# A change to a kernel

A Trainium2 kernel in Tile for eight cores. Each change is traced through the code before it is run; then its result is given, and at the end why.

## The inputs

From the reference program:

~~~python
kernel_name = 'mk_macaron_d1_jaxref_r8_4e8ae1'
~~~

The reference program's inputs, by name, type and shape, before any split over the cores:

~~~text
L0_attn_x: bfloat16 [4, 512, 128]
L0_attn_in_proj_w: bfloat16 [512, 128]
L0_attn_conv_w: bfloat16 [256, 1, 4]
L0_attn_conv_b: bfloat16 [256]
L0_attn_x_proj_w: bfloat16 [40, 256]
L0_attn_dt_proj_w: bfloat16 [256, 8]
L0_attn_dt_proj_b: bfloat16 [256]
L0_attn_A_log: bfloat16 [256, 16]
L0_attn_D: bfloat16 [256]
L0_attn_out_proj_w: bfloat16 [128, 256]
L0_ffn_gate_w: bfloat16 [8, 128]
L0_ffn_w1: bfloat16 [8, 512, 128]
L0_ffn_w2: bfloat16 [8, 128, 512]
L0_ffn_w3: bfloat16 [8, 512, 128]
~~~

## The kernel

This version passes the check below.

~~~python
from itertools import zip_longest
from concourse import mybir
import concourse.bass as bass
F32 = mybir.dt.float32
BF = mybir.dt.bfloat16
I32 = mybir.dt.int32
U32 = mybir.dt.uint32
AF = mybir.ActivationFunctionType
OP = mybir.AluOpType
AX = mybir.AxisListType
ET = mybir.EngineType
ALL8 = [list(range(8))]
def input_shard_spec():
    return {
        "L0_attn_x": (("core_a", "core_b"), "hbm", None),
        "L0_attn_A_log": ("hbm", None),
        "L0_attn_dt_proj_w": ("hbm", None),
        "L0_attn_dt_proj_b": ("hbm",),
        "L0_attn_D": ("hbm",),
    }
def weave(*gens):
    for _ in zip_longest(*gens):
        pass
def run(gen):
    for _ in gen:
        pass
def kernel(tc, ins, outs):
    nc = tc.nc
    ins = {k: v[(slice(None),) * len(v.shape)] for k, v in ins.items()}
    with tc.sbuf_pool(name="w", bufs=1) as wp, tc.sbuf_pool(name="a", bufs=1) as ap, \
            tc.sbuf_pool(name="d", bufs=3) as dp, tc.psum_pool(name="ps", bufs=1) as ps:
        with tc.manual_schedule(engines={ET.PE, ET.Activation, ET.DVE, ET.SP}):
            body(tc, nc, ins, outs, wp, ap, dp, ps)
def body(tc, nc, ins, outs, wp, ap, dp, ps):
    V, S, G, T = nc.vector, nc.scalar, nc.gpsimd, nc.tensor
    def pbank(tag="h", bufs=4, dt=F32, shape=(128, 512)):
        return ps.tile(list(shape), dt, name="ps_" + tag, tag=tag, bufs=bufs)
    def mbank(dt=F32, shape=(128, 512)):
        return pbank(tag="m", bufs=1, dt=dt, shape=shape)
    def ybank(shape=(128, 512)):
        return pbank(tag="y", bufs=1, shape=shape)
    def abank(shape=(128, 512)):
        return pbank(tag="acc", bufs=2, shape=shape)
    pool_ops = []
    def abank_bf(shape):
        return pbank(tag="acc", bufs=2, dt=BF, shape=shape)
    x_bf = ap.tile([128, 2, 128], BF, name="x_bf")
    gw = wp.tile([8, 128], BF, name="gw")
    w1T = wp.tile([128, 1, 4096], BF, name="w1T")
    w3T = wp.tile([128, 1, 4096], BF, name="w3T")
    w2T = wp.tile([128, 4, 1024], BF, name="w2T")
    w1f = ins["L0_ffn_w1"].rearrange("e f h -> (e f) h")
    w3f = ins["L0_ffn_w3"].rearrange("e f h -> (e f) h")
    w2f = ins["L0_ffn_w2"].rearrange("e h f -> (e h) f")
    alog = wp.tile([128, 16], BF, name="alog")
    ipn = wp.tile([128, 4, 128], BF, name="ipn")
    opn = wp.tile([128, 256], BF, name="opn")
    xpn = wp.tile([32, 256], BF, name="xpn")
    xp8 = wp.tile([8, 256], BF, name="xp8")
    dtw = wp.tile([128, 8], BF, name="dtw")
    cw = wp.tile([128, 2, 4], BF, name="cw")
    vec = wp.tile([128, 4], BF, name="vec")
    def ld1(dst, src, a, b):
        nc.sync.dma_start_transpose(out=dst[:, :, a * 512:b * 512], in_=src[a * 512:b * 512])
    def ld2(a, b):
        nc.sync.dma_start_transpose(out=w2T[:, :, a * 128:b * 128], in_=w2f[a * 128:b * 128])
    nc.sync.dma_start(out=x_bf[:], in_=ins["L0_attn_x"].rearrange("b (j p) c -> p (b j) c", p=128))
    nc.scalar.dma_start(out=ipn[:], in_=ins["L0_attn_in_proj_w"].rearrange("(c p) h -> p c h", p=128))
    nc.scalar.dma_start(out=cw[:], in_=ins["L0_attn_conv_w"].rearrange("(c p) o k -> p c (o k)", p=128))
    nc.scalar.dma_start(out=gw[:], in_=ins["L0_ffn_gate_w"])
    ld1(w1T, w1f, 0, 2)
    nc.scalar.dma_start(out=alog[:], in_=ins["L0_attn_A_log"])
    ld1(w3T, w3f, 0, 2)
    ld2(0, 2)
    nc.sync.dma_start(out=dtw[:], in_=ins["L0_attn_dt_proj_w"])
    nc.sync.dma_start(out=xpn[:], in_=ins["L0_attn_x_proj_w"][8:40])
    nc.sync.dma_start(out=xp8[:], in_=ins["L0_attn_x_proj_w"][0:8])
    ld1(w1T, w1f, 2, 5)
    ld1(w3T, w3f, 2, 5)
    ld2(2, 5)
    nc.sync.dma_start(out=opn[:], in_=ins["L0_attn_out_proj_w"])
    nc.sync.dma_start(out=vec[:, 0:2], in_=ins["L0_attn_conv_b"].rearrange("(c p) -> p c", p=128))
    ld1(w1T, w1f, 5, 8)
    ld1(w3T, w3f, 5, 8)
    nc.sync.dma_start(out=vec[:, 2:3], in_=ins["L0_attn_dt_proj_b"].rearrange("(p o) -> p o", o=1))
    nc.sync.dma_start(out=vec[:, 3:4], in_=ins["L0_attn_D"].rearrange("(p o) -> p o", o=1))
    ld2(5, 8)
    S.preload_act_table_set("natural_log_exp_and_others")
    eps_t = wp.tile([128, 1], F32, name="eps_t")
    V.memset(eps_t[:], 1e-5)
    ones = wp.tile([128, 1], BF, name="ones")
    V.memset(ones[:], 1.0)
    onesf = wp.tile([128, 1], F32, name="onesf")
    V.memset(onesf[:], 1.0)
    xin = ap.tile([128, 515], BF, name="xin")
    V.memset(xin[:, 0:3], 0.0)
    pid_v = V.partition_id()
    b2 = V.snap((pid_v // 2) * 2)
    half = V.snap(pid_v % 2)
    oth = V.snap(1 - half)
    vhs = (half, oth)
    idb = wp.tile([128, 128], BF, name="idb")
    idf = wp.tile([128, 128], F32, name="idf")
    G.affine_select(out=idf[:], in_=onesf[:].broadcast_to([128, 128]), compare_op=OP.is_equal, fill=0.0, base=0,
                    pattern=[[-1, 128]], channel_multiplier=1)
    V.tensor_copy(idb[:], idf[:])
    iota8 = wp.tile([128, 8], F32, name="iota8")
    G.iota(iota8[:], pattern=[[1, 8]], base=0, channel_multiplier=0, allow_small_or_imprecise_dtypes=True)
    def g_stats(xt, js, mv):
        st = dp.tile([128, 2, 6], F32, name="st", tag="st")
        for j in js:
            V.bn_stats(st[:, j, :], xt[:, j, :])
        yield
        for j in js:
            V.bn_aggr(mv[:, j, :], st[:, j, :])
        yield
    def g_rstd_dve(mv, r, js):
        jl = slice(js[0], js[-1] + 1)
        n = len(js)
        v = dp.tile([128, n, 1], F32, name="v", tag="v")
        V.tensor_scalar(v[:], mv[:, jl, 1:2], 1e-5, None, OP.add)
        yield
        yb = dp.tile([128, n, 1], I32, name="yb", tag="yb")
        V.tensor_scalar(yb[:], v[:].bitcast(I32), 1, None, OP.logical_shift_right)
        yield
        yi = dp.tile([128, n, 1], I32, name="yi", tag="yi")
        V.tensor_scalar(yi[:], yb[:], -1.0, 1597463007.0, OP.mult, OP.add)
        yield
        y = yi[:].bitcast(F32)
        for it in range(2):
            t1 = dp.tile([128, n, 1], F32, name="t1", tag="t1")
            V.scalar_tensor_tensor(t1[:], y, -0.5, y, OP.mult, OP.mult)
            yield
            t2 = dp.tile([128, n, 1], F32, name="t2", tag="t2")
            V.tensor_tensor(t2[:], t1[:], v[:], OP.mult)
            yield
            yn = r[:, jl, :] if it == 1 else dp.tile([128, n, 1], F32, name="yn", tag="yn")[:]
            V.scalar_tensor_tensor(yn, t2[:], 1.5, y, OP.add, OP.mult)
            y = yn
            yield
    def rstd_act(mv, r, js):
        jl = slice(js[0], js[-1] + 1)
        lv = dp.tile([128, len(js), 1], F32, name="lv", tag="lv")
        S.activation(lv[:], mv[:, jl, 1:2], AF.Ln, bias=eps_t[:])
        S.activation(r[:, jl, :], lv[:], AF.Exp, scale=-0.5)
    def apply_ln(out, xt, mv, r, j):
        V.tensor_scalar(out[:, j, :], xt[:, j, :], mv[:, j, 0:1], r[:, j, :], OP.subtract, OP.mult)
    class F:
        pass
    def ffn_state():
        f = F()
        f.mv = ap.tile([128, 2, 2], F32, name="mv", tag="mv", bufs=2)
        f.r = ap.tile([128, 2, 1], F32, name="r", tag="r", bufs=2)
        f.xn = ap.tile([128, 2, 128], F32, name="xn", tag="xn", bufs=2)
        f.xnT = ap.tile([128, 2, 128], BF, name="xnT", tag="xnT", bufs=2)
        f.xnTf = ap.tile([128, 2, 128], F32, name="xnTf", tag="xnTf", bufs=2)
        f.wt = ap.tile([128, 2, 8], F32, name="wt", tag="wt", bufs=2)
        return f
    def transp(f, js):
        jl = slice(js[0], js[-1] + 1)
        pt = mbank(shape=(128, len(js), 128))
        for k, j in enumerate(js):
            T.transpose(pt[:, k, :], f.xn[:, j, :], idf[:])
        S.copy(f.xnT[:, jl, :], pt[:])
        V.tensor_copy(f.xnTf[:, jl, :], pt[:])
    def g_gate(f, js):
        n = len(js)
        jl = slice(js[0], js[-1] + 1)
        sp = mbank(shape=(128, n, 8))
        for k, j in enumerate(js):
            T.matmul(sp[:, k, :], f.xnTf[:, j, :], gT[:], start=True, stop=True)
        def tl(name, shape, dt=F32):
            return dp.tile([128] + list(shape), dt, name=name, tag="g_" + name, bufs=2)
        s = tl("s", (n, 8))
        V.tensor_copy(s[:], sp[:])
        yield
        top = tl("top", (n, 8))
        idx = tl("idx", (n, 8), U32)
        for k in range(n):
            V.max(top[:, k, :], s[:, k, :])
        yield
        for k in range(n):
            V.max_index(idx[:, k, :], top[:, k, :], s[:, k, :])
        SH = [128, n, 2, 8]
        tk = top[:, :, 0:2].unsqueeze(3).broadcast_to(SH)
        d = tl("d", (n, 2, 8))
        V.tensor_tensor(d[:], tk, top[:].unsqueeze(2).broadcast_to(SH), OP.subtract)
        yield
        ab = tl("ab", (n, 8))
        V.scalar_tensor_tensor(ab[:], top[:], -1.0, top[:], OP.mult, OP.max)
        th = tl("th", (n, 2, 8))
        S.activation(th[:], d[:], AF.Tanh, scale=0.5)
        yield
        idxf = tl("idxf", (n, 2))
        V.tensor_copy(idxf[:], idx[:, :, 0:2])
        fac = tl("fac", (n, 2, 8))
        V.tensor_tensor(fac[:], tk, ab[:].unsqueeze(2).broadcast_to(SH), OP.max)
        yield
        oh = tl("oh", (n, 2, 8))
        V.tensor_tensor(oh[:], iota8[:].unsqueeze(1).unsqueeze(1).broadcast_to(SH),
                        idxf[:].unsqueeze(3).broadcast_to(SH), OP.is_equal)
        keep = tl("keep", (n, 2, 8))
        V.scalar_tensor_tensor(keep[:], fac[:], 0.02, d[:], OP.mult, OP.is_ge)
        yield
        den = tl("den", (n, 2, 8))
        V.tensor_scalar(den[:], th[:], 1.0, -0.5, OP.add, OP.mult)
        V.memset(keep[:, :, 1, 0:1], 0.0)
        yield
        V.reciprocal(den[:], den[:])
        num = tl("num", (n, 2, 8))
        V.scalar_tensor_tensor(num[:], th[:], 1.0, keep[:], OP.subtract, OP.mult)
        yield
        ee = tl("ee", (n, 2, 8))
        V.tensor_tensor(ee[:], num[:], den[:], OP.mult)
        yield
        ssum = tl("ssum", (n, 2))
        V.tensor_reduce(ssum[:], ee[:], AX.X, OP.add)
        yield
        V.reciprocal(ssum[:], ssum[:])
        yield
        wk = tl("wk", (n, 2, 8))
        V.tensor_tensor(wk[:], oh[:], ssum[:].unsqueeze(3).broadcast_to(SH), OP.mult)
        yield
        V.tensor_tensor(f.wt[:, jl, :], wk[:, :, 0, :], wk[:, :, 1, :], OP.add)
        yield
    def unit_h1(f, e, j):
        h1 = pbank()
        for c in range(4):
            T.matmul(h1[:, c * 128:(c + 1) * 128], w1T[:, 0, e * 512 + c * 128:e * 512 + (c + 1) * 128],
                     f.xnT[:, j, :], start=True, stop=True)
        s1 = ap.tile([128, 512], BF, name="s1", tag="s1", bufs=16)
        S.activation(s1[:], h1[:], AF.Silu)
        return s1
    def unit_h3(e, rhs, s1, on_pool):
        h3 = pbank()
        for c in range(4):
            T.matmul(h3[:, c * 128:(c + 1) * 128], w3T[:, 0, e * 512 + c * 128:e * 512 + (c + 1) * 128],
                     rhs, start=True, stop=True)
        hh = ap.tile([128, 512], BF, name="hh", tag="hh", bufs=8)
        if on_pool:
            t3 = dp.tile([128, 512], BF, name="t3", tag="t3")
            S.copy(t3[:], h3[:])
            pool_ops.append(G.tensor_tensor(hh[:], t3[:], s1[:], OP.mult))
        else:
            V.tensor_tensor(hh[:], h3[:], s1[:], OP.mult)
        return hh
    def unit_y(e, hh, y, start, stop):
        for c in range(4):
            T.matmul(y, hh[:, c * 128:(c + 1) * 128], w2T[:, c, e * 128:(e + 1) * 128],
                     start=start and c == 0, stop=stop and c == 3)
    def warm(src, n):
        wpst = ybank()
        for _ in range(n):
            T.matmul(wpst[:], idb[:], src, start=True, stop=True)
    idb4 = idb[:].unsqueeze(1).broadcast_to([128, 4, 128])
    vecf = wp.tile([128, 4], F32, name="vecf")
    cwo = wp.tile([128, 2, 4], F32, name="cwo")
    wcn = wp.tile([128, 2, 4, 128], BF, name="wcn")
    ipz = wp.tile([128, 1, 128], BF, name="ipz")
    wc = wp.tile([128, 2, 4, 128], BF, name="wc")
    wz = wp.tile([128, 128], BF, name="wz")
    opT = wp.tile([128, 2, 128], BF, name="opT")
    xpT = wp.tile([128, 2, 32], BF, name="xpT")
    wB = wp.tile([128, 2, 8, 16], BF, name="wB")
    wC = wp.tile([128, 2, 8, 16], BF, name="wC")
    dtwT = wp.tile([8, 128], BF, name="dtwT")
    wdt = wp.tile([128, 2, 128], BF, name="wdt")
    dD = wp.tile([128, 128], BF, name="dD")
    def g_prep1():
        V.tensor_copy(ipz[:], ipn[:, bass.ds(half + 2, 1), :])
        for c in range(2):
            V.tensor_copy(cwo[:, c:c + 1, :], cw[:, bass.ds(vhs[c], 1), :])
        yield
        for c in range(2):
            for k in range(4):
                V.tensor_scalar(wcn[:, c:c + 1, k, :], ipn[:, bass.ds(vhs[c], 1), :], cwo[:, c, k:k + 1], None, OP.mult)
                if k % 2:
                    yield
    def prep_wc():
        tp = abank_bf((128, 8, 128))
        for c in range(2):
            for k in range(4):
                T.transpose(tp[:, c * 4 + k], wcn[:, c, k, :], idb[:])
        S.copy(wc[:].rearrange("p c k f -> p (c k f)"), tp[:].rearrange("p a f -> p (a f)"))
    def g_prep2():
        tp = abank_bf((128, 512))
        T.transpose(tp[:, 0:128], ipz[:, 0, :], idb[:])
        T.transpose(tp[:8, 128:256], dtw[:], idb[:])
        for c in range(2):
            T.transpose(tp[:, 256 + c * 32:288 + c * 32], xpn[:, c * 128:(c + 1) * 128], idb[:32, :32])
        V.tensor_copy(wz[:], tp[:, 0:128])
        V.tensor_copy(dtwT[:], tp[:8, 128:256])
        yield
        V.tensor_copy(xpT[:].rearrange("p c f -> p (c f)"), tp[:, 256:320])
        wps2 = abank((128, 2, 128))
        for c in range(2):
            T.matmul(wps2[:, c, :], xp8[:, c * 128:(c + 1) * 128], dtwT[:], start=True, stop=True)
        for c in range(2):
            V.tensor_copy(wdt[:, c:c + 1, :], wps2[:, bass.ds(vhs[c], 1), :])
        yield
        for c in range(2):
            V.tensor_copy(wB[:, c], xpT[:, bass.ds(vhs[c], 1), 0:16].broadcast_to([128, 8, 16]))
            V.tensor_copy(wC[:, c], xpT[:, bass.ds(vhs[c], 1), 16:32].broadcast_to([128, 8, 16]))
        yield
    def prep3():
        tp = mbank(dt=BF, shape=(128, 2, 128))
        for c in range(2):
            T.transpose(tp[:, c], opn[:, c * 128:(c + 1) * 128], idb[:])
        V.tensor_copy(opT[:], tp[:])
        for c in range(2):
            V.tensor_copy(vecf[:, c:c + 1], vec[:, bass.ds(vhs[c], 1)])
        V.tensor_copy(vecf[:, 2:4], vec[:, 2:4])
        V.tensor_scalar(dD[:], idb[:], vecf[:, 3:4], None, OP.mult)
    f = ffn_state()
    run(g_stats(x_bf, (0, 1), f.mv))
    rstd_act(f.mv, f.r, (0, 1))
    run(g_prep1())
    An = wp.tile([128, 16], F32, name="An")
    S.activation(An[:], alog[:], AF.Exp)
    S.preload_act_table_set("silu_and_others")
    gps = mbank(dt=BF, shape=(128, 8))
    T.transpose(gps[:], gw[:], idb[:8, :8])
    warm(idb4, 4)
    gT = wp.tile([128, 8], F32, name="gT")
    V.tensor_copy(gT[:], gps[:])
    for j in range(2):
        apply_ln(f.xn, x_bf, f.mv, f.r, j)
    transp(f, (0, 1))
    prep_wc()
    Ab = wp.tile([128, 16], BF, name="Ab")
    V.tensor_scalar(Ab[:], An[:], -1.0, None, OP.mult)
    R = wp.tile([128, 16, 8, 16], BF, name="R")
    RA = wp.tile([128, 16, 8, 16], BF, name="RA")
    for dst, src in ((R, ones[:].unsqueeze(1).broadcast_to([128, 128, 16])),
                     (RA, Ab[:].unsqueeze(1).broadcast_to([128, 128, 16]))):
        G.affine_select(out=dst[:].rearrange("p i a s -> p (i a) s"), in_=src, compare_op=OP.is_equal, fill=0.0, base=0,
                        pattern=[[-1, 128], [0, 16]], channel_multiplier=1)
    E0 = wp.tile([128, 248], BF, name="E0")
    G.affine_select(out=E0[:], in_=ones[:].broadcast_to([128, 248]), compare_op=OP.is_ge, fill=0.0, base=16 * 120,
                    pattern=[[-16, 248]], channel_multiplier=1)
    last_g = G.affine_select(out=E0[:], in_=E0[:], compare_op=OP.is_ge, fill=0.0, base=15 - 16 * 120,
                             pattern=[[16, 248]], channel_multiplier=-1)
    def g_ffn(f, resid, out, units, pool_set, look, side_steps, fill=((), ())):
        gg = g_gate(f, (0, 1))
        next(gg)
        def chain():
            yield from fill[0]
            yield from gg
            yield from fill[1]
        side = chain()
        s1, tick = {}, 0
        todo = []
        ybanks, ycount, ycols = {}, {}, {}
        accs, acnt = {}, {0: 0, 1: 0}
        state = {"side": True, "nb": 0}
        outq = []
        def step_side(n):
            for _ in range(n):
                if state["side"] and next(side, "end") == "end":
                    state["side"] = False
        def do_y(e, j, hh):
            key = (j, e // 4)
            if key not in ybanks:
                if state["nb"] >= 2:
                    step_side(100)
                    flush_scale()
                ybanks[key] = ybank((128, 4, 128)) if state["nb"] % 2 == 0 else mbank(shape=(128, 4, 128))
                state["nb"] += 1
            unit_y(e, hh, ybanks[key][:, e % 4], True, True)
            ycount[key] = ycount.get(key, 0) + 1
            if ycount[key] == 4:
                todo.append((tick + 1, "scale", key, lambda: do_scale(key)))
        def do_scale(key):
            j, q = key
            if state["side"]:
                todo.append((tick + 1, "scale", key, lambda: do_scale(key)))
                return
            sc = ap.tile([128, 4, 128], BF, name="sc", tag="sc", bufs=3)
            V.tensor_tensor(sc[:], ybanks[key][:], f.wt[:, j, 4 * q:4 * q + 4].unsqueeze(2).broadcast_to([128, 4, 128]), OP.mult)
            todo.append((tick + 2, "acc", key, lambda: do_acc(key, sc)))
        def do_acc(key, sc):
            j, q = key
            if j not in accs:
                accs[j] = abank((128, 128))
            for k in range(4):
                T.matmul(accs[j][:], idb[:], sc[:, k, :], start=acnt[j] == 0, stop=acnt[j] == 7)
                acnt[j] += 1
            if acnt[j] == 8:
                V.tensor_tensor(out[:, j, :], accs[j][:], resid[:, j, :], OP.add)
                outq.append(j)
        def flush_scale():
            for it in [i for i in todo if i[1] == "scale"]:
                todo.remove(it)
                it[3]()
        def service(force=False):
            for it in sorted([i for i in todo if force or i[0] <= tick], key=lambda i: i[0]):
                if it in todo:
                    todo.remove(it)
                    it[3]()
        for n in range(-look, len(units)):
            m = n + look
            if m < len(units):
                s1[units[m]] = unit_h1(f, *units[m])
            if n < 0:
                step_side(side_steps)
                continue
            tick += 1
            e, j = units[n]
            on_pool = n in pool_set
            hh = unit_h3(e, f.xnT[:, j, :], s1[e, j], on_pool)
            todo.append((tick + (3 if on_pool else 2), "y", (e, j), lambda e=e, j=j, hh=hh: do_y(e, j, hh)))
            service()
            step_side(side_steps)
            while outq:
                yield outq.pop(0)
        step_side(100)
        while todo:
            tick += 1
            service()
            while outq:
                yield outq.pop(0)
    x1 = ap.tile([128, 2, 128], F32, name="x1")
    grp = lambda a, b: [(e, j) for e in range(a, b) for j in range(2)]
    for q in g_ffn(f, x_bf, x1, [(0, 0), (1, 0), (0, 1), (1, 1), (2, 0), (3, 0), (2, 1), (3, 1),
                                   (4, 0), (4, 1), (5, 0), (6, 0), (7, 0), (5, 1), (6, 1), (7, 1)],
                   (1, 4, 6, 9, 11, 13), 3, 3, ((), g_prep2())):
        pass
    tc.hold_ready_signals(ALL8, pool_ops[-1].ins)
    xn2 = ap.tile([128, 2, 128], BF, name="xn2")
    mine = ap.tile([128, 2, 128], BF, name="mine")
    every = ap.tile([128, 2, 8, 128], BF, name="every")
    def exchange(pairs, after):
        with tc.collective(replica_groups=ALL8, shared_outs=[d for d, _ in pairs], sems=len(pairs)) as cc:
            ns = []
            for q, (dst, src) in enumerate(pairs):
                ns.append(cc.remote_dma_broadcast_einops(dst, src, remote_sem=cc.sems[q], repeat="R p f -> S p R f"))
            for q, (dst, src) in enumerate(pairs):
                cc.wait_inc(cc.sems[q], ns[q], acquire=[dst])
                after(q)
    warm(idb4, 6)
    S.preload_act_table_set("natural_log_exp_and_others")
    mv2 = ap.tile([128, 2, 2], F32, name="mv", tag="mv", bufs=2)
    r2 = ap.tile([128, 2, 1], F32, name="r", tag="r", bufs=2)
    run(g_stats(x1, (0, 1), mv2))
    rstd_act(mv2, r2, (0, 1))
    S.preload_act_table_set("silu_and_others")
    pt2 = mbank(dt=BF, shape=(128, 2, 128))
    for j in range(2):
        apply_ln(xn2, x1, mv2, r2, j)
        T.transpose(pt2[:, j], xn2[:, j, :], idb[:])
    V.tensor_copy(mine[:], pt2[:])
    def put_xin(j):
        V.tensor_copy(xin[:, 3:515].rearrange("p (r j t) -> p r j t", r=2, j=2)[:, :, j, :],
                      every[:, j, bass.ds(b2, 2), :])
    prep3()
    warm(mine[:].rearrange("p j t -> p (j t)").unsqueeze(1).broadcast_to([128, 2, 256]), 5)
    exchange([(every[:, j], mine[:, j, :]) for j in range(2)], put_xin)
    u = ap.tile([128, 2, 512], BF, name="u")
    sz = ap.tile([128, 512], BF, name="sz")
    dt_ = ap.tile([128, 512], BF, name="dt_")
    dtu = ap.tile([128, 512], BF, name="dtu")
    Br = ap.tile([128, 512], BF, name="Br")
    Cr = ap.tile([128, 512], BF, name="Cr")
    ygs = ap.tile([128, 8, 256], BF, name="ygs")
    G.memset(ygs[:], 0.0)
    zp = pbank()
    T.matmul(zp[:], wz[:], xin[:, 3:515], start=True, stop=True)
    S.activation(sz[:], zp[:], AF.Silu)
    for c in range(2):
        up = pbank()
        for k in range(4):
            T.matmul(up[:], wc[:, c, k, :], xin[:, k:k + 512], start=(k == 0), stop=(k == 3))
        S.activation(u[:, c, :], up[:], AF.Silu, bias=vecf[:, c:c + 1])
    dtp, bps, cps, yp = pbank(), pbank(), ybank(), abank()
    for c in range(2):
        for p_, w_ in ((dtp, wdt[:, c, :]), (bps, wB[:, c].rearrange("p a b -> p (a b)")),
                       (cps, wC[:, c].rearrange("p a b -> p (a b)"))):
            T.matmul(p_[:], w_, u[:, c, :], start=(c == 0), stop=(c == 1))
    S.activation(dt_[:], dtp[:], AF.Softplus, bias=vecf[:, 2:3])
    V.tensor_copy(Br[:], bps[:])
    V.tensor_tensor(dtu[:], dt_[:], u[:, 0, :], OP.mult)
    V.tensor_copy(Cr[:], cps[:])
    T.matmul(yp[:], dD[:], u[:, 0, :], start=True, stop=False)
    S.preload_act_table_set("natural_log_exp_and_others")
    with tc.manual_schedule(engines={ET.Pool}):
        dBs, hss, dAs = {}, {}, {}
        ON_POOL = (3, 6, 9)
        pend = []
        def hc(i):
            hC = dp.tile([128, 512], BF, name="hC", tag="hC", bufs=8)
            if i in ON_POOL:
                G.tensor_tensor(hC[:], hss[i][:], Cr[:], OP.mult)
                pend.append((i + 10, i, hC))
            else:
                V.tensor_tensor(hC[:], hss[i][:], Cr[:], OP.mult)
                pend.append((i + 6, i, hC))
        nmm = 0
        for i in range(24):
            if i < 16:
                p1 = pbank()
                T.matmul(p1[:], RA[:, i].rearrange("p a b -> p (a b)"), dt_[:], start=True, stop=True)
                warm(dt_[:], 1)
                p2 = pbank()
                T.matmul(p2[:], R[:, i].rearrange("p a b -> p (a b)"), dtu[:], start=True, stop=True)
                dA = dp.tile([128, 512], F32, name="dA", tag="dA", bufs=8)
                dAs[i] = dA
                dB = dp.tile([128, 512], BF, name="dB", tag="dB", bufs=8)
                dBs[i] = dB
                S.activation(dA[:], p1[:], AF.Exp)
                if i == 0:
                    V.tensor_tensor(dB[:], p2[:], Br[:], OP.mult)
                else:
                    dx = dp.tile([128, 512], BF, name="dx", tag="dx", bufs=6)
                    S.copy(dx[:], p2[:])
                    G.tensor_tensor(dB[:], dx[:], Br[:], OP.mult)
            if 1 <= i <= 16:
                hs = dp.tile([128, 512], BF, name="hs", tag="hs", bufs=8)
                V.tensor_tensor_scan(hs[:], dAs[i - 1][:], dBs[i - 1][:], 0.0, OP.mult, OP.add)
                hss[i - 1] = hs
            if i >= 2 and i - 2 < 16 and i - 2 not in ON_POOL:
                hc(i - 2)
            if i >= 6 and i - 6 in ON_POOL:
                hc(i - 6)
            for it in [q for q in pend if q[0] <= i]:
                pend.remove(it)
                nmm += 1
                T.matmul(yp[:], E0[:, 120 - 8 * it[1]:248 - 8 * it[1]], it[2][:], start=False, stop=(nmm == 16))
    assert nmm == 16
    V.tensor_tensor(ygs[:, bass.ds(b2, 2), :], yp[:].rearrange("p (h t) -> p h t", h=2),
                    sz[:].rearrange("p (h t) -> p h t", h=2), OP.mult)
    yall = ap.tile([128, 8, 256], BF, name="yall")
    yo = ap.tile([128, 2, 256], BF, name="yo")
    x2 = ap.tile([128, 2, 128], F32, name="x2")
    x3 = ap.tile([128, 2, 128], BF, name="x3")
    f = ffn_state()
    warm(idb4, 7)
    with tc.collective(replica_groups=ALL8, shared_outs=[yall[:]], sems=1) as cc:
        n_ = cc.remote_dma_broadcast_einops(yall[:], ygs[:], remote_sem=cc.sems[0], rearrange="R p S f -> S p R f")
        cc.wait_inc(cc.sems[0], n_, acquire=[yall[:]])
    V.tensor_copy(yo[:], yall[:, bass.ds(b2, 2), :])
    for j in range(2):
        op_ = pbank(shape=(128, 128))
        for c in range(2):
            T.matmul(op_[:], yo[:, c, j * 128:(j + 1) * 128], opT[:, c, :], start=(c == 0), stop=(c == 1))
        V.tensor_tensor(x2[:, j, :], op_[:], x1[:, j, :], OP.add)
    warm(idb4, 4)
    run(g_stats(x2, (0, 1), f.mv))
    rstd_act(f.mv, f.r, (0, 1))
    S.preload_act_table_set("silu_and_others")
    for j in range(2):
        apply_ln(f.xn, x2, f.mv, f.r, j)
    transp(f, (0, 1))
    warm(idb4, 1)
    fin = ap.tile([128, 2, 8, 128], BF, name="fin")
    ov = outs[0][:, :, :].rearrange("b (h j p) c -> j p (b h) c", j=2, h=2)
    col = lambda j, a, b: [(e, j) for e in range(a, b)]
    for j in g_ffn(f, x2, x3, col(0, 0, 8) + col(1, 0, 8), (1, 3, 6, 9, 12), 3, 2):
        def store(q):
            nc.sync.dma_start(out=ov[j], in_=fin[:, j])
        exchange([(fin[:, j], x3[:, j, :])], store)
~~~

## The check

Each version is built for the chip and then run in the instruction-level simulator with its race detector on. The run must end, and the outputs must be finite and agree with the reference within bounds. A version can fail by a data race, a semaphore race, a deadlock, NaN or inf, wrong values, a read of memory that it has not written, or a refusal by the build. The simulator fills memory that was never written with NaN and refuses most reads of bytes that still belong to an earlier tile. Tile gives a tile its slot at its first write; tiles of one tag take their slots in the order in which the code first writes them, while other ready work may be reordered; a deadlock over slots is found when the kernel is built. The race detector takes semaphore waits and drains, with what follows from them, as order. Queue order serves between TensorE's matmuls and transposes, except in the row-tile case below; on another engine it does not order a compute instruction's write after an earlier compute instruction's read, whatever the distance. It also counts as data races, when nothing orders them, two engines on one PSUM bank and 32-partition quadrant, reads included; two matmuls from different row tiles of one tiling mode into one bank and quadrant; and two Pool instructions in which different Q7 cores both read or both write the same 16 partitions, the cores being counted from each operand's start partition. A wait on an engine's compute instruction covers its earlier compute instructions. Most reads of SBUF or PSUM bytes last written under another tensor's name are refused, padding included.

## Change 1, to the kernel above

~~~diff
--- before.py
+++ after.py
@@ -65,11 +65,11 @@
     def ld2(a, b):
         nc.sync.dma_start_transpose(out=w2T[:, :, a * 128:b * 128], in_=w2f[a * 128:b * 128])
     nc.sync.dma_start(out=x_bf[:], in_=ins["L0_attn_x"].rearrange("b (j p) c -> p (b j) c", p=128))
-    nc.scalar.dma_start(out=ipn[:], in_=ins["L0_attn_in_proj_w"].rearrange("(c p) h -> p c h", p=128))
-    nc.scalar.dma_start(out=cw[:], in_=ins["L0_attn_conv_w"].rearrange("(c p) o k -> p c (o k)", p=128))
     nc.scalar.dma_start(out=gw[:], in_=ins["L0_ffn_gate_w"])
+    nc.scalar.dma_start(out=alog[:], in_=ins["L0_attn_A_log"])
     ld1(w1T, w1f, 0, 2)
-    nc.scalar.dma_start(out=alog[:], in_=ins["L0_attn_A_log"])
+    nc.sync.dma_start(out=ipn[:], in_=ins["L0_attn_in_proj_w"].rearrange("(c p) h -> p c h", p=128))
+    nc.sync.dma_start(out=cw[:], in_=ins["L0_attn_conv_w"].rearrange("(c p) o k -> p c (o k)", p=128))
     ld1(w3T, w3f, 0, 2)
     ld2(0, 2)
     nc.sync.dma_start(out=dtw[:], in_=ins["L0_attn_dt_proj_w"])
@@ -314,7 +314,6 @@
     f = ffn_state()
     run(g_stats(x_bf, (0, 1), f.mv))
     rstd_act(f.mv, f.r, (0, 1))
-    run(g_prep1())
     An = wp.tile([128, 16], F32, name="An")
     S.activation(An[:], alog[:], AF.Exp)
     S.preload_act_table_set("silu_and_others")
@@ -326,7 +325,7 @@
     for j in range(2):
         apply_ln(f.xn, x_bf, f.mv, f.r, j)
     transp(f, (0, 1))
-    prep_wc()
+    run(g_prep1())
     Ab = wp.tile([128, 16], BF, name="Ab")
     V.tensor_scalar(Ab[:], An[:], -1.0, None, OP.mult)
     R = wp.tile([128, 16, 8, 16], BF, name="R")
@@ -340,9 +339,8 @@
                     pattern=[[-16, 248]], channel_multiplier=1)
     last_g = G.affine_select(out=E0[:], in_=E0[:], compare_op=OP.is_ge, fill=0.0, base=15 - 16 * 120,
                              pattern=[[16, 248]], channel_multiplier=-1)
-    def g_ffn(f, resid, out, units, pool_set, look, side_steps, fill=((), ())):
+    def g_ffn(f, resid, out, units, pool_set, look, side_steps, fill=((), ()), early=None, direct=()):
         gg = g_gate(f, (0, 1))
-        next(gg)
         def chain():
             yield from fill[0]
             yield from gg
@@ -354,12 +352,19 @@
         accs, acnt = {}, {0: 0, 1: 0}
         state = {"side": True, "nb": 0}
         outq = []
+        base = ap.tile([128, 2, 128], F32, name="base", tag="fbase")
         def step_side(n):
             for _ in range(n):
                 if state["side"] and next(side, "end") == "end":
                     state["side"] = False
         def do_y(e, j, hh):
             key = (j, e // 4)
+            if j in direct and e >= 4:
+                yb = ybank((128, 128)) if state["nb"] % 2 == 0 else mbank(shape=(128, 128))
+                state["nb"] += 1
+                unit_y(e, hh, yb[:], True, True)
+                todo.append((tick + 1, "stt", key, lambda: do_stt(e, j, yb)))
+                return
             if key not in ybanks:
                 if state["nb"] >= 2:
                     step_side(100)
@@ -383,10 +388,26 @@
             if j not in accs:
                 accs[j] = abank((128, 128))
             for k in range(4):
-                T.matmul(accs[j][:], idb[:], sc[:, k, :], start=acnt[j] == 0, stop=acnt[j] == 7)
+                T.matmul(accs[j][:], idb[:], sc[:, k, :], start=acnt[j] == 0, stop=acnt[j] == (3 if j in direct else 7))
                 acnt[j] += 1
+            if j in direct and acnt[j] == 4:
+                V.tensor_tensor(base[:, j, :], accs[j][:], resid[:, j, :], OP.add)
             if acnt[j] == 8:
                 V.tensor_tensor(out[:, j, :], accs[j][:], resid[:, j, :], OP.add)
+                outq.append(j)
+        def do_stt(e, j, yb):
+            if acnt[j] < 4:
+                for it in [i for i in todo if i[1] in ("scale", "acc") and i[2] == (j, 0)]:
+                    todo.remove(it)
+                    it[3]()
+                for it in [i for i in todo if i[1] in ("scale", "acc") and i[2] == (j, 0)]:
+                    todo.remove(it)
+                    it[3]()
+            assert acnt[j] >= 4
+            acnt[j] += 1
+            dst = out if acnt[j] == 8 else base
+            V.scalar_tensor_tensor(dst[:, j, :], yb[:], f.wt[:, j, e:e + 1], base[:, j, :], OP.mult, OP.add)
+            if acnt[j] == 8:
                 outq.append(j)
         def flush_scale():
             for it in [i for i in todo if i[1] == "scale"]:
@@ -402,7 +423,9 @@
             if m < len(units):
                 s1[units[m]] = unit_h1(f, *units[m])
             if n < 0:
-                step_side(side_steps)
+                step_side(side_steps if n > -look else 1)
+                if n == -1 and early is not None:
+                    early()
                 continue
             tick += 1
             e, j = units[n]
@@ -423,7 +446,7 @@
     grp = lambda a, b: [(e, j) for e in range(a, b) for j in range(2)]
     for q in g_ffn(f, x_bf, x1, [(0, 0), (1, 0), (0, 1), (1, 1), (2, 0), (3, 0), (2, 1), (3, 1),
                                    (4, 0), (4, 1), (5, 0), (6, 0), (7, 0), (5, 1), (6, 1), (7, 1)],
-                   (1, 4, 6, 9, 11, 13), 3, 3, ((), g_prep2())):
+                   (1, 4, 6, 9, 11, 13), 3, 3, ((), g_prep2()), prep_wc, (0, 1)):
         pass
     tc.hold_ready_signals(ALL8, pool_ops[-1].ins)
     xn2 = ap.tile([128, 2, 128], BF, name="xn2")
@@ -554,7 +577,7 @@
     fin = ap.tile([128, 2, 8, 128], BF, name="fin")
     ov = outs[0][:, :, :].rearrange("b (h j p) c -> j p (b h) c", j=2, h=2)
     col = lambda j, a, b: [(e, j) for e in range(a, b)]
-    for j in g_ffn(f, x2, x3, col(0, 0, 8) + col(1, 0, 8), (1, 3, 6, 9, 12), 3, 2):
+    for j in g_ffn(f, x2, x3, col(0, 0, 8) + col(1, 0, 8), (1, 3, 6, 9, 12), 3, 2, direct=(1,)):
         def store(q):
             nc.sync.dma_start(out=ov[j], in_=fin[:, j])
         exchange([(fin[:, j], x3[:, j, :])], store)
~~~

### Trace

1. The diff, hunk by hunk.
 - Loads: `ipn` and `cw` move from the scalar queue to sync, and `alog` moves ahead of the first `ld1`.
 - `run(g_prep1())` moves behind `transp`. `prep_wc()` leaves its place and becomes the `early` callback.
 - `g_ffn` gains `early` and `direct`, loses `next(gg)`, and gains `base` (SBUF, tag `fbase`, 1 KiB a partition).
 - `do_y` gains a direct branch. For j in `direct` and e >= 4, one `[128,128]` tile per unit alternates between tag `y` (bufs=1) and tag `m` (bufs=1).
 - `do_acc` stops at 3 for a direct j and writes `base`. `do_stt` is new.
 - The preamble steps 3, 1, 1 and then calls `early`.
 - Call 1 passes `prep_wc, (0, 1)`. Call 2 passes `direct=(1,)`.

2. Loads and preparation. `g_prep1` reads `ipn` and `cw` on DVE, and both have DMAs earlier in the code. `An` still reads `alog` after its load. `prep_wc` transposes `wcn`, which `run(g_prep1())` writes before `g_ffn` begins. `wc` is first read after the exchange. Tile supplies the waits, so this closes.

3. Is the gate still complete before `f.wt` is read? In call 1 the side chain has 13 gate yields and 3 from `g_prep2`. Calls to it are 3+1+1 in the preamble, then 3 per tick, so the totals are 8, 11, 14, 17 after ticks 1 to 4. The 17th call sets `state["side"]` to False at tick 4. `do_stt` has no test of `state["side"]`, but it first runs much later. In call 2 there are 13 yields: 4 in the preamble, then 2 per tick, ending at tick 5. This closes.

4. Operands of `V.scalar_tensor_tensor(dst[:, j, :], yb[:], f.wt[:, j, e:e + 1], base[:, j, :], OP.mult, OP.add)`: one tensor from PSUM, a `[128,1]` scalar and one SBUF tensor. The Trainium skill's PSUM page allows VectorE one PSUM tensor input. The in-place `base` names the same elements in and out. `base[:, j, :]` is first written by `do_acc` at `acnt[j] == 4`, and the assert holds `do_stt` behind that. These are legal.

5. Call 1 bank order. Unit n runs at tick n+1; its y falls 2 ticks later, or 3 for a Pool unit.
 - Key (0,0) takes `y` at tick 3, key (1,0) takes `m` at tick 5. Scale (0,0) is issued at 9 and scale (1,0) at 11.
 - Tick 11: y(4,0) takes `y`, whose reader was issued at 9. Then acc (0,0) and scale (1,0) follow.
 - Tick 13: y(4,1) takes `m`, y(5,0) takes `y`; scale (1,0) at 11 and stt(4,0) at 12 precede them. acc (1,0) also runs at 13.
 - Tick 15: y(6,0) takes `m`, y(7,0) takes `y`; their previous readers were issued at 14.
 - Tick 17: y(5,1) takes `m`, y(6,1) takes `y`.

6. Tick 18 of call 1: y(7,1) was appended at tick 16, ahead of stt(5,1) and stt(6,1) from tick 17. `sorted` is stable, so y(7,1), with `nb` 9, is issued first and needs the `m` slot of y(5,1), whose reader comes later in the code. Is that a cycle? stt(5,1) needs the y(5,1) matmuls, already ahead on PE, and `base[:, 1]`, whose accumulation was issued at 13. Nothing it needs lies behind y(7,1) on PE. DVE can run it, and the slot comes free. No cycle here; this late reader is harmless.

7. Call 2, with units `col(0, 0, 8) + col(1, 0, 8)` and Pool set (1, 3, 6, 9, 12).
 - Key (0,0): `y`, `nb` becomes 1 at tick 3. It completes at 7, is scaled at 8 and accumulated at 10.
 - Key (0,1): `m`, `nb` becomes 2 at tick 7. It completes at 10.
 - Tick 11: y of (0,1), key (1,0). `nb` is 2, so `flush_scale` issues the scale of (0,1) and the new tile takes `y`; `nb` becomes 3.
 - Key (1,0) completes when unit 11, (3,1), has its y at tick 14. Its scale is due at 15.
 - Unit 12, (4,1), is a Pool unit at tick 13, so its y is due at 16. Unit 13, (5,1), at tick 14, is also due at 16. Unit 14, (6,1), at tick 15, is due at 17.

8. Ticks 15 to 17 of call 2, in list order.
 - Tick 15: `todo.append((tick + (3 if on_pool else 2), "y", ...` puts y(6,1) in the list for 17. Only then does `service()` run scale (1,0), which appends `(tick + 2, "acc", ...)`, also 17.
 - Tick 16: y(4,1) takes `m` (`nb` 3), y(5,1) takes `y` (`nb` 4). Each appends an stt for 17.
 - Tick 17, stable sort: y(6,1), acc (1,0), stt(4,1), stt(5,1).

9. Is this late reader harmless, as in step 6? y(6,1) has `nb` 5 and calls `mbank(shape=(128, 128))`. Tag `m` has one slot, held by the tile of y(4,1) until stt(4,1) has read it. stt(4,1) reads `base[:, 1, :]`. That is written by `V.tensor_tensor(base[:, j, :], accs[j][:], resid[:, j, :], OP.add)`, which needs the four `T.matmul(accs[j][:], idb[:], sc[:, k, :], ...)` of acc (1,0). Those matmuls are issued on PE after the matmuls of y(6,1).

10. Can something break the ring? `body` runs under `tc.manual_schedule(engines={ET.PE, ET.Activation, ET.DVE, ET.SP})`, so PE keeps code order. The direct branch returns before the `flush_scale` guard, and that guard would flush only scales. The forced accumulation in `do_stt` acts only when `do_stt` itself runs, which is after y(6,1) is already in the PE stream; by then acc (1,0) has run in list order and the assert passes. A second `m` slot does not exist. The ring stands: y(6,1) on PE waits for the `m` slot, the slot for stt(4,1), stt(4,1) for `base`, `base` for acc (1,0), and acc (1,0) stands behind y(6,1) on PE.

11. Remaining places. Tag `fbase` with one slot: call 1's last use of `base` precedes call 2's first write. Tag `acc` holds at most the two accumulators of one call. For j=0 in call 2 the accumulation stops at 7 and writes `x3` at tick 13, as intended.

12. Weighing. The loads, the preparation order and call 1 close. Call 2 has a slot cycle at tick 17 that depends on no timing, only on code order, and it is met while the kernel is being built, before any value is computed. The forecast is a deadlock over the single `m` slot.

Verdict before the run: it deadlocks (chance of passing: 4 in 100).

### Result

The version deadlocked.

~~~text
concourse.bass_interp.DeadlockException: Deadlock detected!
Tile ps_m_1403 (needed by I-1404, InstMatmult from kernel.py::249) is waiting for a slot of tag 'm' of pool 'ps' (bufs=1); all of that tag's slots are held by ps_m_1393.
If the tiles on a line above must be live at the same time, raise bufs= for their tag or give some of them another tag.
Core 0, ins I-1405, InstMatmult from kernel.py::249 deadlocked waiting for instruction I-1404, InstMatmult from kernel.py::249 to start in instruction I-1405
Core 0, ins I-1406, InstMatmult from kernel.py::249 deadlocked waiting for instruction I-1405, InstMatmult from kernel.py::249 to start in instruction I-1406
Core 0, ins I-1409, InstMatmult from kernel.py::391 deadlocked waiting for instruction I-1407, InstMatmult from kernel.py::249 to start in instruction I-1409
Core 0, ins I-1410, InstMatmult from kernel.py::391 deadlocked waiting for instruction I-1409, InstMatmult from kernel.py::391 to start in instruction I-1410
Core 0, ins I-1411, InstMatmult from kernel.py::391 deadlocked waiting for instruction I-1410, InstMatmult from kernel.py::391 to start in instruction I-1411
Core 0, ins I-1413, InstTensorTensor from kernel.py::394 deadlocked waiting for instruction I-1412, InstMatmult from kernel.py::391 to complete in instruction I-1413
Core 0, ins I-1414, InstTensorScalarPtr from kernel.py::409 deadlocked waiting for instruction I-1413, InstTensorTensor from kernel.py::394 to complete in instruction I-1414
Core 0, ins I-1415, InstTensorScalarPtr from kernel.py::409 deadlocked waiting for instruction I-1414, I
~~~

## Trying a fix

Steps 8 to 10 found it: ps_m_1403 is the tile of y(6,1), first written by I-1404; ps_m_1393 is y(4,1)'s. acc (1,0) at kernel.py::391 (I-1409 onward) queues behind it; base at 394 is I-1413, stt(4,1) at 409 is I-1414. The accumulation must precede direct tiles.

~~~diff
--- before.py
+++ after.py
@@ -361,4 +361,8 @@
             key = (j, e // 4)
             if j in direct and e >= 4:
+                for _ in range(2):
+                    for it in [i for i in todo if i[1] in ("scale", "acc") and i[2] == (j, 0)]:
+                        todo.remove(it)
+                        it[3]()
                 yb = ybank((128, 128)) if state["nb"] % 2 == 0 else mbank(shape=(128, 128))
                 state["nb"] += 1
~~~

At tick 16 of call 2, y(4,1) first issues acc (1,0), whose scale was issued at 15. At 17, y(6,1) waits only for stt(4,1), whose base no longer needs later PE work. In call 1 the accumulations move ahead of y(4,0) and y(4,1) within ticks 11 and 13; their scales were issued at 9 and 11. Tag acc gains no tile. A race or value fault hidden by the failed build is the remaining risk, a modest one. Chance of passing: 88 in 100.

The patched version passed the check.

The pass confirms that pulling the accumulation forward breaks the ring; nothing was run on a chip. "must precede direct tiles" is too strong: preceding y(6,1) suffices, and step 6 had call 1 close unpatched. "waits only for stt(4,1)" omits y(6,1)'s own `hh`. The patch cures the fault; it also moves the accumulation ahead of y(4,1) and moves those of call 1, which the ring did not require. Late stt readers stay, and are harmless as long as they need no PE work behind the new tile.

## Why change 1 failed

By the check's text a tile takes its slot at its first write, and by the code's `tc.manual_schedule` PE keeps code order. A one-slot tag is therefore safe only if the old reader needs no PE work behind the new tile's first matmul. The kernel before the change ran `flush_scale()` before reusing a bank, and no reader of a `y` or `m` tile in `g_ffn` then depended on an accumulation behind the new tile's first matmul on PE.

On a chip. The build stops while the instructions are being ordered, so no program exists and nothing reaches a chip.

The trace in hindsight. The forecast was right. Steps 7 to 10 decided it, and their tick counts recount correctly.

Step 1 is false in "The preamble steps 3, 1, 1": `side_steps if n > -look else 1` gives 1, 3, 3. Step 3 repeats it in "3+1+1" and "8, 11, 14, 17": the preamble total is 7, then 10, 13 and 16, and the 17th call, which ends the chain, falls in tick 4. Its "4 in the preamble" for call 2 is 5. The end ticks, 4 and 5, survive.

Step 11's "Tag `acc` holds at most the two accumulators of one call" leaves out the tiles of `prep_wc` and `g_prep2`, and `yp`.

The failing run bears out step 9's ring, though its message does not name units. The patched version's pass agrees with it, and with step 6, whose late reader in call 1 the patch leaves in place.

To carry over. When a change gives more tiles a one-slot PSUM tag from a deferred work list, list each tick's entries in sorted order. Check that the old tile's reader does not wait, through data or through its own engine's queue, for the new tile's first matmul or any PE instruction issued behind it.
